# A change to a kernel

A Trainium2 kernel in Tile. Each change is traced through the code before it is run; then its result is given, and at the end why.

## The inputs

From the reference program:

~~~python
kernel_name = 'mk_adj_resnorm_d4_adj_512_b3d574'
~~~

The reference program's inputs, by name, type and shape:

~~~text
x: float32 [3327, 512]
adj: int32 [3327, 3327]
L0_gnn_W: float32 [8, 512, 64]
L0_gnn_a: float32 [8, 128]
L1_gnn_W_nb: float32 [512, 512]
L1_gnn_b_nb: float32 [512]
L1_gnn_W_line: float32 [512, 512]
L1_gnn_b_line: float32 [512]
L2_gnn_W: float32 [512, 512]
L2_gnn_a: float32 [1, 8, 128]
L3_gnn_W: float32 [512, 512]
L3_gnn_a: float32 [256, 1]
~~~

## The kernel

This version passes the check below. Parts that the changes do not touch are left out, as marked.

~~~python
from contextlib import ExitStack
import concourse.bass as bass
import concourse.tile as tile
from concourse import mybir
from concourse._compat import with_exitstack
F32 = mybir.dt.float32
F32R = mybir.dt.float32r
BF = mybir.dt.bfloat16
F8 = mybir.dt.float8e4
I32 = mybir.dt.int32
AF = mybir.ActivationFunctionType
ALU = mybir.AluOpType
# ... lines 13 to 15 left out
P = 128
# ... lines 17 to 34 left out
):
    nc = tc.nc
    N, F = x.shape
    NT = (N + P - 1) // P
# ... lines 39 to 41 left out
    NS = F // P
    HALF = NT // 2
    FW = F // 2
    assert F == 512 and NT % 2 == 0 and N < NP and NT < 32
    IW = HALF * P
    NA = (HALF + 1) // 2
    WA, WB = NA * P, IW - NA * P
    CUTS = ((0, WA // 2), (WA // 2, WA), (WA, WA + WB // 2), (WA + WB // 2, IW))
    assert WA // 2 <= 512
    PIECES = (0, 48, 72, 32)
    EARLY = 10
    QUADS = [(s, min(4, HALF - s)) for s in range(0, HALF, 4)]
# ... lines 54 to 56 left out
    qp = ctx.enter_context(tc.tile_pool(name="q", bufs=2, space=PSUM))
    ident = const.tile([P, P], F32, name="ident")
# ... lines 59 to 76 left out
    eps = const.tile([P, 1], F32, name="eps")
# ... lines 78 to 83 left out
    c1w = const.tile([P, 2, 2, 4], F32, name="c1w")
# ... lines 85 to 94 left out
    rec = const.tile([P, NT, 8], F32, name="rec")
# ... lines 96 to 101 left out
    mask_at = []
# ... lines 103 to 125 left out
        mv = pool.tile([P, 4, 2], F32, name="mv")
        rs = pool.tile([P, 4, 2], F32, name="rs")
# ... lines 128 to 140 left out
        H, D = layer.H, layer.D
        ys, xs, steps = [], [], []
        def load():
            for t in range(t0, t0 + n):
                xr = xpool.tile([P, F], F32, name="xr", tag="hb") if xpool else \
                    pool.tile([P, F], F32, name="xr", bufs=xbufs)
# ... lines 147 to 151 left out
        def divide(s):
            h = ys[s]
            ins = nc.vector.tensor_tensor(h.rearrange("p (h d) -> p h d", h=H), h.rearrange("p (h d) -> p h d", h=H),
                                          rec[:, t0 + s, :H].rearrange("p (h e) -> p h e", e=1).to_broadcast([P, H, D]),
                                          op=ALU.mult)
            if pinned and t0 > 2:
                tc.keep_in_program_order(ins)
            if layer.elu:
                e = pool.tile([P, F], F32, name="e", bufs=ebufs)
                ins = nc.scalar.activation(e, h, AF.Exp)
                if pinned and layer.li == 2 and (t0, s) == (2, 0):
                    tc.keep_in_program_order(ins)
                xs.append(e)
# ... lines 165 to 180 left out
        ys, steps = finish_steps(*a)
# ... lines 182 to 184 left out
    class Layer:
# ... lines 186 to 196 left out
            self.rc = pool.tile([P, NT, H], F32, name="rc")
            self.qc = pool.tile([P, NT, H], F32, name="qc")
            self.sc = pool.tile([P, NT, H], F32, name="sc")
            self.bi = pool.tile([P, NT, H], F32, name="bi")
        def piece_columns(self, pool):
            HS = self.HS
            self.sden = pool.tile([P, NT, 88 * HS], BF, name="sden")
            nc.gpsimd.memset(self.sden, 0.0)
            self.sm = pool.tile([P, NT, 32 * HS], BF, name="sm")
# ... lines 206 to 211 left out
                pt = ps.tile([P, FC, P], F32, name="pt")
# ... lines 213 to 217 left out
        def project2(self, pool, bank, wsb, xT, t):
            H, D = self.H, self.D
# ... lines 220 to 235 left out
        def mean(self, pool, bank, wsb):
# ... lines 237 to 239 left out
            for e in range(2):
                pm = bank(e)
                for c in range(FC):
                    nc.tensor.matmul(pm[:, :FW], xm[:, c:c + 1].to_broadcast([P, P]), wsb[:, c, e, :FW],
                                     start=c == 0, stop=c == FC - 1)
                nc.scalar.mul(ms[:, e * FW:(e + 1) * FW], pm[:, :FW], 1.0 / N)
            nc.sync.dma_start(out=self.vd[NP - 1:NP, :], in_=ms[0:1, :])
# ... lines 247 to 253 stand in the diff
            def clamp():
                ins = nc.vector.tensor_scalar(rc, rc, RCLAMP, -RCLAMP, op0=ALU.min, op1=ALU.max)
                if pinned:
                    tc.keep_in_program_order(ins)
                nc.scalar.activation(rc, rc, AF.Exp, scale=ALPHA - 1.0)
            def quad(s0, n):
                t0 = half * HALF + s0
                pr = qp.tile([P, 4 * P], F32, name="pr", tag="q")
                for s in range(n):
                    nc.tensor.transpose(pr[:H, s * P:(s + 1) * P], self.rc[:, t0 + s, :], ident)
                rr = pool.tile([H, 4 * P], F32, name="rr", tag=tag, bufs=bufs)
                nc.scalar.copy(rr[:, :n * P], pr[:H, :n * P])
                nc.sync.dma_start(out=self.rd[:, t0 * P:(t0 + n) * P], in_=rr[:, :n * P])
            def scales():
                nc.scalar.activation(qc, qc, AF.Exp, scale=1.0 - ALPHA)
                nc.vector.tensor_scalar(sc.bitcast(I32), qc.bitcast(I32), 0x7F800000, None,
                                        op0=ALU.bitwise_and)
# ... lines 271 to 304 stand in the diff
            return [r_]
        def wide_rows(self, ring, u):
            r_ = ring.pop(0)
            ring.append(r_)
            r_ = r_[0].tile([P, 2, IW], F32, name=r_[1])
            if u.wide:
                nc.gpsimd.dma_start(out=r_.rearrange("p k i -> p (k i)"), in_=self.rd[u.h:u.h + 1, :].to_broadcast([P, NP]))
            else:
                for k in range(2):
# ... lines 314 to 319 stand in the diff
            i0 = half * IW
            heads = list(range(s * HS, (s + 1) * HS))
            rb, self.first_rows = self.first_rows or self.rows(rp, half, s), None
            started, self.started = self.started, {}
            po = [po_p.tile([P, 512], F32, name=f"po{c}") for c in range(4)]
            if s == 0:
                self.pd = [po_p.tile([P, 512], F32, name=f"pd{c}") for c in range(2)]
                self.seen = set()
            pd, seen = self.pd, self.seen
            def den(j0, ys):
                def go(c, j, k, e, lhsT, rhs, w_, last):
                    kk = 2 * e + (k if HS == 2 else j % 2)
# ... lines 332 to 339 left out
                if s == (j0 // 2 % NS if HS == 2 else 0):
                    for j, c, k, e in order:
                        a_, w_ = part(c, e)
                        go(c, j0 + j, k, e, self.sm[:, j0 + j, 32 * k:32 * k + 32],
                           mask_at[0](j0 + j, i0 + a_, w_), w_, False)
                o = PIECES[s] - 8 * s
                for j, c, k, e in order:
                    a_, w_ = part(c, e)
# ... lines 348 to 371 stand in the diff
                    for k in range(HS):
                        nc.tensor.matmul(po[c][k * D:(k + 1) * D, :z - a_], vj[:, j % 2, k * D:(k + 1) * D],
                                         ts[k][:, a_:z], start=j == 0, stop=j == NT - 1)
                late.append(ys)
                if j % 4 == 0 and j > 0:
                    for j_ in (j - 4, j - 2):
                        den(j_, [late.pop(0), late.pop(0)])
                if background:
                    background.pop(0)()
                if aside:
                    aside.pop(0)()
            if ending:
# ... lines 384 to 390 stand in the diff
            by_dma = HS == 1 and not final
            for c, (a_, z) in enumerate(CUTS):
                if by_dma:
                    nc.vector.transpose(ob[:, a_:z], po[c][:, :z - a_])
                elif c or HS == 2:
                    nc.scalar.copy(ob[:, a_:z], po[c][:, :z - a_])
                else:
                    nc.vector.tensor_copy(ob[:, a_:z], po[c][:, :z - a_])
            start(1)
            t0 = half * HALF
            def transposed(s0, n):
                pt = qp.tile([P, 4, P], F32, name="pt", tag="q")
                for q in range(n):
                    nc.tensor.transpose(pt[:, q, :], ob[:, (s0 + q) * P:(s0 + q + 1) * P], ident)
                if final:
                    return final(s, s0, n, pt)
                if HS == 2 and half == 1 and s == NS - 1 and n < 4:
                    hb = vp.tile([P, n, P], F32, name="hb", tag="vj")
                elif HS == 2 and half == 1 and s == NS - 1 and s0 >= 8:
                    hb = sp.tile([P, 4, P], F32, name="hb", tag="db", bufs=1)
                else:
                    hb = sp.tile([P, 4, P], F32, name="hb")
                nc.scalar.copy(hb[:, :n], pt[:, :n])
                nc.sync.dma_start(out=hd[(t0 + s0) * P:(t0 + s0 + n) * P, s * P:(s + 1) * P]
                                  .rearrange("(t p) f -> p t f", p=P), in_=hb[:, :n])
# ... lines 416 to 431 left out
            db = sp.tile([P, WA], F32, name="db", bufs=1)
# ... lines 433 to 451 left out
                def place(eng=nc.gpsimd):
                    pes = yp.tile([P, HALF, 2, 2, NS], F32, name="pes", tag="y")
                    held.append(pes)
                    for kk in range(4):
                        q0, nq = (0, NA) if kk < 2 else (NA, HALF - NA)
                        src = dd[32 * kk:32 * kk + 32, :4 * nq].rearrange("i (q m) x -> m i q x", m=4)
                        for m in range(4):
                            ins = eng.dma_start(out=pes[32 * m:32 * m + 32, q0:q0 + nq, kk % 2]
                                                .rearrange("p q o s -> p q (o s)"), in_=src[m])
                            if end and kk + m == 0:
                                tc.keep_in_program_order(ins)
# ... lines 463 to 487 left out
            def sums():
                pe = po[0][:, :2 * HALF * H].rearrange("p (q o h) -> p q o h", q=HALF, o=2) if final else \
                    qp.tile([P, HALF, 2, H], F32, name="pe", tag="q")
                held.append(pe)
                for q in range(HALF):
                    e = int(q >= NA)
                    cc = c1[:, :, 8 * e:8 * e + 8] if HS == 2 else c1w[:, :, e, :]
                    nc.tensor.matmul(pe[:, q, :, :], db[:, (q - e * NA) * P:(q - e * NA + 1) * P], cc,
                                     start=True, stop=True)
            def reciprocals():
                pv = held[0].rearrange("p t o (k s) -> p t o k s", k=HS)
                for k in range(HS):
                    ins = nc.vector.tensor_tensor(r_[:, :, k, ss], pv[:, :, 0, k, ss], rc[:, :, k, ss], op=ALU.mult)
                    if HS == 2:
# ... lines 502 to 518 stand in the diff
                    tc.tile_pool(name="at_s", bufs=2, reuse_waits="tile") as sp, \
                    tc.tile_pool(name="at_po", bufs=1, space=PSUM, reuse_waits="tile") as po_p:
                pools = (tp, yp, vp, rp, sp, po_p)
                jobs = []
                aside = list(aside)
                self.started = {}
                units = [(half, s) for half in range(2) for s in range(NS)] + [None]
                for n, (half, s) in enumerate(units[:-1]):
                    if extra:
# ... lines 528 to 535 stand in the diff
                    f()
    class Unit:
        def __init__(self, group, pos, of, half=None, head=None):
            self.group, self.pos, self.of = group, pos, of
            self.wide, self.half, self.h = half is None, half, head
            self.slot = head // 2
            self.parity = head % 2
            self.first, self.last = pos == 0, pos == of - 1
# ... lines 544 to 552 left out
    def unit8(self, pools, n, ring, background, aside, ending=None):
        tp, yp, vp, sp, po_p = pools
        u = UNITS[n]
        D = self.D
        rb, self.first_rows = self.first_rows or self.wide_rows(ring, u), None
        po = [po_p.tile([P, 512], F32, name=f"po{c}") for c in range(4)]
# ... lines 559 to 564 left out
        pd, seen = self.pd, self.seen
        f0 = u.h * D
        FV = D if u.wide else 2 * D
# ... lines 568 to 586 left out
        def weights(j, t, y, k):
            if u.wide:
                h, to, yo, ro, m = u.h, *(a.rearrange("p k i -> p (k i)") for a in (t, y, rb)), mask_at[0](j, 0, NP)
            else:
                h, to, yo, ro, m = u.h + k, t[:, k, :], y[:, k, :], rb[:, k, :], mask_at[0](j, u.base(k), IW)
            nc.vector.scalar_tensor_tensor(to, ro, self.qc[:, j, h:h + 1], m, op0=ALU.max, op1=ALU.mult)
            nc.scalar.activation(yo, to, AF.Sigmoid, bias=self.bi[:, j, h:h + 1],
                                 scale=self.sc[:, j, h:h + 1], saturate=False)
        made = {}
        late = []
        for j in range(NT):
            if j % 2 == 0:
                vj = vp.tile([P, 2, FV], F32, name="vj")
# ... lines 600 to 623 left out
        ob = sp.tile([P, IW], F32, name="ob", bufs=1)
        for c, (a_, z) in enumerate(CUTS):
            nc.scalar.copy(ob[:, a_:z], po[c][:, :z - a_])
        def transposed(s0, n_):
            pt = qp.tile([P, 4, P], F32, name="pt", tag="q")
            for q in range(n_):
                nc.tensor.transpose(pt[:, q, :], ob[:, (s0 + q) * P:(s0 + q + 1) * P], ident)
            if end and n_ < 4:
                hb = vp.tile([P, n_, P], F32, name="hb", tag="vj")
            elif end and s0 >= 8:
                hb = sp.tile([P, 4, P], F32, name="hb", tag="db", bufs=1)
            else:
                hb = sp.tile([P, 4, P], F32, name="hb")
            nc.scalar.copy(hb[:, :n_], pt[:, :n_])
            for k in range(2 if u.wide else 1):
                w_ = D if u.wide else 2 * D
                r0 = u.base(k) + s0 * P
                nc.sync.dma_start(out=hd[r0:r0 + n_ * P, f0:f0 + w_].rearrange("(t p) f -> p t f", p=P),
                                  in_=hb[:, :n_, k * w_:(k + 1) * w_])
        nothing = lambda: None
        jobs = [nothing, nothing]
        for s0, n_ in QUADS:
# ... lines 646 to 648 left out
        slots = slice(1, NS) if u.wide else slice(0, 1)
# ... lines 650 to 652 left out
        db = sp.tile([P, WA], F32, name="db", bufs=1)
# ... lines 654 to 659 left out
            def sums():
                pe = qp.tile([P, HALF, 2, 2 * NS], F32, name="pe", tag="q")
                held.append(pe)
                for q in range(HALF):
                    e = int(q >= NA)
                    nb = WB // 2 // P
                    x_ = q * P if not e else (q - NA) // nb * (WA // 2) + (q - NA) % nb * P
                    nc.tensor.matmul(pe[:, q, :, :], db[:, x_:x_ + P], c1[:, :, 8 * e:8 * e + 8], start=True, stop=True)
# ... lines 668 to 702 left out
        held = []
        def place(pool):
            pes = pool.tile([P, HALF, 2, 2, NS], F32, name="pes", tag="pes", bufs=1)
            held.append(pes)
            for kk in range(4):
                q0, nq = (0, NA) if kk < 2 else (NA, HALF - NA)
                src = dd[32 * kk:32 * kk + 32, :4 * nq].rearrange("i (q m) x -> m i q x", m=4)
                for m in range(4):
                    ins = nc.sync.dma_start(out=pes[32 * m:32 * m + 32, q0:q0 + nq, kk % 2]
                                            .rearrange("p q o s -> p q (o s)"), in_=src[m])
                    if kk + m == 0:
                        tc.keep_in_program_order(ins)
# ... lines 715 to 727 left out
        self.late = [place, lambda pool: finish_sums()]
        return jobs
    def attention8(self, ring, extra, aside, ending):
        with tc.tile_pool(name="at_t", bufs=3, reuse_waits="tile") as tp, \
                tc.tile_pool(name="at_y", bufs=3, reuse_waits="tile") as yp, \
                tc.tile_pool(name="at_v", bufs=3, reuse_waits="tile") as vp, \
                tc.tile_pool(name="at_s", bufs=2, reuse_waits="tile") as sp, \
                tc.tile_pool(name="at_po", bufs=1, space=PSUM, reuse_waits="tile") as po_p:
# ... lines 736 to 747 left out
        i0 = q * QW
# ... lines 749 to 755 left out
        i0 = q * QW
# ... lines 757 to 761 left out
    def mask_steps(pool, pieces, lag, on_act, pinned, ahead=0):
        held = []
        def step(k):
            if k < len(pieces):
                held.append(mask_load(pool, *pieces[k], nc.scalar if k < ahead else nc.sync))
            if k >= lag:
                ins = mask_set(held[k - lag], *pieces[k - lag], on_act=(k - lag) in on_act)
                if pinned:
                    tc.keep_in_program_order(ins)
                held[k - lag] = None
        return [lambda k=k: step(k) for k in range(len(pieces) + lag)]
    def count_jobs(pool, half):
        jobs = []
        for s0, n in QUADS:
# ... lines 776 to 784 left out
            def none(i0=i0, w_=w_, held=held):
                ct = pool.tile([P, 4 * P], BF, name="ct", tag="hb")
                nc.scalar.copy(ct[:, :w_], held["p"][:, :w_])
                pn = qp.tile([P, 4 * P], F32, name="pn", tag="q")
                nc.tensor.matmul(pn[:, :w_], below, ct[:, :w_], start=True, stop=True)
                nc.vector.tensor_scalar(ct[:, :w_], pn[:, :w_], 128.0, None, op0=ALU.min)
                nc.sync.dma_start(out=ctd[:, i0:i0 + w_], in_=ct[:NT + 1, :w_])
                nb = pool.tile([P, 4 * P], F8, name="nb", tag="hb")
                nc.vector.tensor_scalar(nb[:, :w_], ct[:, :w_], 0.0, None, op0=ALU.is_equal, saturate=False)
                nc.sync.dma_start(out=mask0[P - 1:P, NT - 1, i0:i0 + w_], in_=nb[NT:NT + 1, :w_])
# ... lines 795 to 801 stand in the diff
        def start(self):
            self.early = self.pools.enter_context(tc.tile_pool(name="mk_a", bufs=1, side="right", reuse_waits="tile"))
            self.tiles = {j: self.early.tile([P, NP], F8, name=f"mk{j}") for j in range(self.FIRST)}
        def rest(self):
            pool = self.pools.enter_context(tc.tile_pool(name="mk_b", bufs=1, reuse_waits="tile"))
            for j in range(self.FIRST, NT):
                self.tiles[j] = pool.tile([P, NP], F8, name=f"mk{j}")
        def load(self, j, half, eng=nc.sync):
            hs = slice(half * IW, (half + 1) * IW)
            ins = eng.dma_start(out=self.tiles[j][:, hs], in_=md[j * P:(j + 1) * P, hs])
# ... lines 812 to 815 left out
    mask_tiles = MaskTiles()
    def sage(first, first_pool, xin, prev, nxt, wsrc, dst, ring):
# ... lines 818 to 821 left out
        RING, AHEAD, FIRST = 16, 8, 8
        with tc.tile_pool(name="sg_z", bufs=1, reuse_waits="tile") as zp, \
                tc.tile_pool(name="sg_k", bufs=1, reuse_waits="tile") as kpa, \
                tc.tile_pool(name="sg_m", bufs=2, reuse_waits="tile") as mbp, \
                tc.tile_pool(name="sg_c", bufs=3, reuse_waits="tile") as cyp:
# ... lines 827 to 874 left out
            with tc.tile_pool(name="sa_w", bufs=1, reuse_waits="tile") as wp, \
                    tc.tile_pool(name="sa", bufs=2, reuse_waits="tile") as fp, \
                    tc.tile_pool(name="sa_t", bufs=2, reuse_waits="tile") as sp, \
# ... lines 878 to 883 left out
                    pt = ps.tile([P, FC, P], F32, name="pt")
# ... lines 885 to 915 left out
                        pt = ps.tile([P, FC, P], F32, name="pt")
# ... lines 917 to 945 left out
            with tc.tile_pool(name="sb_w", bufs=1, reuse_waits="tile") as wp, \
                    tc.tile_pool(name="sb_k", bufs=1, reuse_waits="tile") as kpb, \
                    tc.tile_pool(name="sb", bufs=1, reuse_waits="tile") as sp, \
                    tc.tile_pool(name="sb_ps", bufs=1, space=PSUM, reuse_waits="tile") as ps, \
                    tc.tile_pool(name="sb_pk", bufs=1, space=PSUM, reuse_waits="tile") as pkp:
# ... lines 951 to 978 left out
                for b in range(len(blocks)):
                    t0, i0 = blocks[b]
                    for s in range(G):
# ... lines 982 to 993 left out
                        if t0 + s == 0:
                            tc.keep_in_program_order(nc.vector.tensor_copy(
                                wsb[:, :, :, FW:], wa[nxt.li].rearrange("p c (e h) -> p c e h", e=2)))
                        y = output(acc, t0 + s)
                        held = {}
                        def job1(y=y, t=t0 + s, held=held):
                            held["xT"] = nxt.project1(sp, ps, y, t, t < NT - 2)
                        def job2(t=t0 + s, held=held):
# ... lines 1002 to 1007 stand in the diff
                            mask_tiles.load(j, 0, nc.gpsimd)
                        nxt.first_rows = nxt.wide_rows(ring, UNITS[0])
                while jobs:
                    jobs.pop(0)()
                nxt.mean(sp, bank, wsb)
    def third(first):
        with tc.tile_pool(name="col3", bufs=1) as cp:
            rp = mask_tiles.early.tile([P, 2, IW], F32, name="rba")
            L3.columns(cp)
            L3.more_columns(cp)
            sums = ExitStack()
            L3.piece_columns(sums.enter_context(tc.tile_pool(name="more3", bufs=1, side="right")))
            with tc.tile_pool(name="p_w", bufs=1, reuse_waits="tile") as wp, \
                    tc.tile_pool(name="p", bufs=3, reuse_waits="tile") as pp, \
                    tc.tile_pool(name="p_f", bufs=2, reuse_waits="tile") as fp, \
                    tc.tile_pool(name="p_ps", bufs=2, space=PSUM, reuse_waits="tile") as ps:
# ... lines 1024 to 1038 left out
                for t0 in range(0, NT, 2):
                    ys = ahead
# ... lines 1041 to 1043 left out
                    for s, y in enumerate(ys):
                        t = t0 + s
                        store_tile(x3, y, t, nc.sync)
                        xT = L3.project1(pp, ps, y, t)
                        if s == 0 and groups:
                            ahead, steps = groups.pop(0)
                            for f in steps:
                                f()
                        if pend:
                            L3.project2(pp, bank, wsb, *pend)
                        pend = (xT, t)
# ... lines 1055 to 1061 stand in the diff
                L3.project2(pp, bank, wsb, *pend)
                L3.mean(pp, bank, wsb)
            with tc.tile_pool(name="f3", bufs=2) as fp, tc.tile_pool(name="f4", bufs=1) as gp:
                g = gp.tile([P, HALF, F], F32, name="g")
                st = gp.tile([P, HALF, 2, 6], F32, name="st4")
                mv = gp.tile([P, HALF, 2], F32, name="mv4")
                rs = gp.tile([P, HALF, 2], F32, name="rs4")
                FB = F - P
# ... lines 1070 to 1072 left out
                def later(s):
                    jobs = []
                    if s == 0:
                        jobs += [none] * 12
                        for t0 in range(0, HALF, 2):
                            ys, steps = finish_steps(fp, x3, L3, t0, min(2, HALF - t0), 2, together=True)
# ... lines 1079 to 1094 left out
                def first_slots(q0, n):
                    y = g[:, q0:q0 + n, :2 * P]
                    xe = []
                    def divide():
                        xr = fp.tile([P, 2, 2 * P], F32, name="xr")
                        nc.gpsimd.dma_start(out=xr[:, :n], in_=x3[(HALF + q0) * P:(HALF + q0 + n) * P, :2 * P]
                                            .rearrange("(q p) f -> p q f", p=P))
                        for q in range(q0, q0 + n):
                            yq = g[:, q, :2 * P].rearrange("p (h d) -> p h d", d=P)
                            nc.vector.tensor_tensor(yq, yq, rec[:, HALF + q, :2].rearrange("p (h e) -> p h e", e=1)
                                                    .to_broadcast([P, 2, P]), op=ALU.mult)
                        e = fp.tile([P, 2, 2 * P], F32, name="e")
                        nc.scalar.activation(e[:, :n], y, AF.Exp)
                        xe.extend((xr, e))
                    def add():
                        xr, e = xe
                        nc.vector.scalar_tensor_tensor(xr[:, :n], e[:, :n], 1.0, xr[:, :n], op0=ALU.min, op1=ALU.add)
                        nc.vector.scalar_tensor_tensor(y, y, 0.0, xr[:, :n], op0=ALU.max, op1=ALU.add)
                    return [divide, add]
                def final(s, q0, n, pt):
                    qs = slice(q0, q0 + n)
                    if s < 2:
# ... lines 1117 to 1171 stand in the diff
        layer.sm1 = a.rearrange("p c x -> p (c x)")[:, :4 * HALF].rearrange("p (t o k) -> p t o k", o=2, k=2)
    fin0 = ExitStack()
    f0 = fin0.enter_context(tc.tile_pool(name="fin0", bufs=1, side="right"))
    with tc.tile_pool(name="mask0", bufs=1, reuse_waits="tile") as mp0, \
            tc.tile_pool(name="col0", bufs=1) as cp, \
            tc.tile_pool(name="at_r0", bufs=1, reuse_waits="tile") as rp:
        ring = [(rp, "rba")]
        mask0 = mp0.tile([P, NT, NP], F8, name="mask")
# ... lines 1180 to 1183 left out
        with tc.tile_pool(name="p_w", bufs=1, reuse_waits="tile") as wp, \
                tc.tile_pool(name="p", bufs=3, reuse_waits="tile") as pp, \
                tc.tile_pool(name="p_r", bufs=8, reuse_waits="tile") as rw0, \
                tc.tile_pool(name="p_ps", bufs=2, space=PSUM, reuse_waits="tile") as ps:
# ... lines 1188 to 1221 left out
            for t in range(1, NT):
# ... lines 1223 to 1228 left out
                if t == HALF + 1:
                    L0.prepare(pp, 0)
                    L0.cut(pp, 0)
                if t == NT - 6:
                    L0.first_rows = L0.wide_rows(ring, UNITS[0])
            L0.project2(pp, bank, wsb, *pend)
            for f in msteps:
                f()
# ... lines 1237 to 1244 stand in the diff
                jobs = []
                for li, wT, a in ((2, w2T, a2), (3, w3T, a3)):
                    held = {}
                    jobs += [lambda k=k, li=li, wT=wT, a=a, held=held:
                             attend(f0, "h", wa[li], wT, a, k, held) for k in range(FC)]
                return jobs
            if n == 3:
                return [lambda t=t: tc.keep_in_program_order(
# ... lines 1253 to 1255 left out
        rest = ExitStack()
        rawp = rest.enter_context(tc.tile_pool(name="raw", bufs=2))
        ring.insert(0, (rest.enter_context(tc.tile_pool(name="at_s0", bufs=1, reuse_waits="tile")), "rbb"))
# ... lines 1259 to 1263 left out
        attention8(L0, ring, first_jobs, [lambda n=n: some(n) for n in range(len(msteps) * 3 // 4 + 1)],
                     ending=lambda sp: ends.extend(finish(f0, x, L0, 0, 2, 2, nc.sync, None, sp)))
        rest.close()
    with tc.tile_pool(name="col2", bufs=1) as cp:
# ... lines 1268 to 1271 left out
        with tc.tile_pool(name="fin2", bufs=1, side="right") as f2:
            ends = []
            mask_at[0] = mask_tiles.at
            mask_tiles.rest()
            with tc.tile_pool(name="at_r2", bufs=1, reuse_waits="tile") as rp, \
                    tc.tile_pool(name="more2", bufs=1, reuse_waits="tile") as mp:
                ring.insert(0, (rp, "rbb"))
# ... lines 1279 to 1286 stand in the diff
                        mask_tiles.load(j + mask_tiles.FIRST, 0)
                    mask_tiles.load(j, 1)
                attention8(L2, ring, second_jobs, [lambda j=j: reload(j) for j in range(NT)],
                           ending=lambda sp: ends.extend(finish(f2, x2, L2, 0, 2, 2, nc.sync, None, sp, 1)))
            third(ends)
        mask_tiles.pools.close()
def _layout(inputs):
# ... lines 1294 to 1318 left out
    arrays, args = {}, []
# ... lines 1320 to 1329 left out
~~~

## The check

Each version is built for the chip and then run in the instruction-level simulator with its race detector on. The run must end, and the outputs must be finite and agree with the reference within bounds. A version can fail by a data race, a semaphore race, a deadlock, NaN or inf, wrong values, a read of memory that it has not written, or a refusal by the build. The simulator fills memory that was never written with NaN and refuses most reads of bytes that still belong to an earlier tile. Tile gives a tile its slot at its first write; tiles of one tag take their slots in the order in which the code first writes them, while other ready work may be reordered; a deadlock over slots is found when the kernel is built.

## Change 1, to the kernel above

~~~diff
--- before.py
+++ after.py
@@ -247,7 +247,7 @@
         def prepare(self, *args, **kwargs):
             for f in self.prepare_steps(*args, **kwargs):
                 f()
-        def prepare_steps(self, pool, half, tag="rr", bufs=2, pinned=False):
+        def prepare_steps(self, pool, half, tag="rr", bufs=2, pinned=False, early=False):
             H = self.H
             ts = slice(half * HALF, (half + 1) * HALF)
             rc, qc, sc, bi = (a[:, ts, :] for a in (self.rc, self.qc, self.sc, self.bi))
@@ -271,34 +271,52 @@
                 nc.vector.reciprocal(sc, sc)
                 nc.vector.tensor_scalar(sc, sc, STEP, None, op0=ALU.mult)
                 nc.vector.scalar_tensor_tensor(bi, qc, -1.0, sc, op0=ALU.mult, op1=ALU.mult)
-            return [clamp] + [lambda s0=s0, n=n: quad(s0, n) for s0, n in QUADS] + [scales]
-        def cut(self, pool, half, tag="pc", bufs=1, pinned=False):
-            H = self.H
+            quads = [lambda s0=s0, n=n: quad(s0, n) for s0, n in QUADS]
+            if early:
+                return [lambda: [clamp(), scales()]] + quads
+            return [clamp] + quads + [scales]
+        def cut(self, *args, **kwargs):
+            for f in self.cut_steps(*args, **kwargs):
+                f()
+        def cut_steps(self, pool, half, tag="pc", bufs=1, pinned=False, casts=None):
+            H, HS = self.H, self.HS
             ts = slice(half * HALF, (half + 1) * HALF)
             qc, dc = self.qc[:, ts, :], self.dc[:, ts, :]
-            pc = pool.tile([P, HALF, H, 8], BF, name="pc", tag=tag, bufs=bufs)
-            nc.gpsimd.memset(pc, 0.0)
-            rest = pool.tile([P, HALF, H], F32, name="rest", bufs=1)
-            for c0 in (0, 3):
+            held = []
+            cast = nc.scalar.copy if casts else nc.vector.tensor_copy
+            def chain(c0):
+                if not c0:
+                    pc = pool.tile([P, HALF, H, 8], BF, name="pc", tag=tag, bufs=bufs)
+                    nc.gpsimd.memset(pc, 0.0)
+                    held.extend((pc, pool.tile([P, HALF, H], F32, name="rest", bufs=1)))
+                pc, rest = held
                 if c0:
                     nc.vector.tensor_tensor(dc, dc, qc, op=ALU.mult)
-                ins = nc.vector.tensor_copy(pc[:, :, :, c0], dc)
-                if pinned:
+                ins = cast(pc[:, :, :, c0], dc)
+                if pinned and not casts:
                     tc.keep_in_program_order(ins)
-                nc.vector.tensor_tensor(rest, dc, pc[:, :, :, c0], op=ALU.subtract)
-                nc.vector.tensor_copy(pc[:, :, :, c0 + 1], rest)
+                ins = nc.vector.tensor_tensor(rest, dc, pc[:, :, :, c0], op=ALU.subtract)
+                if pinned and casts:
+                    tc.keep_in_program_order(ins)
+                cast(pc[:, :, :, c0 + 1], rest)
                 nc.vector.tensor_tensor(rest, rest, pc[:, :, :, c0 + 1], op=ALU.subtract)
-                nc.vector.tensor_copy(pc[:, :, :, c0 + 2], rest)
-            HS = self.HS
-            sv = self.sden.rearrange("p t (k x) -> p t k x", k=HS)
-            for s_ in range(NS):
-                o = PIECES[s_]
-                nc.vector.tensor_copy(sv[:, ts, :, o:o + 6], pc[:, :, s_ * HS:(s_ + 1) * HS, :6])
-            for k in range(HS):
-                m = self.sm[:, ts, 32 * k:32 * k + 32].rearrange("p t (s c) -> p t s c", c=8)
-                for c0, f in ((0, -0.5), (3, -1.0)):
-                    nc.vector.tensor_scalar(m[:, :, :, c0:c0 + 3], pc[:, :, k::HS, c0:c0 + 3], f, None,
-                                            op0=ALU.mult)
+                cast(pc[:, :, :, c0 + 2], rest)
+            def place():
+                pc = held[0]
+                sv = self.sden.rearrange("p t (k x) -> p t k x", k=HS)
+                for s_ in range(NS):
+                    o = PIECES[s_]
+                    (nc.vector.tensor_copy if casts is None else nc.scalar.copy)(
+                        sv[:, ts, :, o:o + 6], pc[:, :, s_ * HS:(s_ + 1) * HS, :6])
+                for k in range(HS):
+                    m = self.sm[:, ts, 32 * k:32 * k + 32].rearrange("p t (s c) -> p t s c", c=8)
+                    for c0, f in ((0, -0.5), (3, -1.0)):
+                        if casts is None:
+                            nc.vector.tensor_scalar(m[:, :, :, c0:c0 + 3], pc[:, :, k::HS, c0:c0 + 3], f, None,
+                                                    op0=ALU.mult)
+                        else:
+                            nc.scalar.mul(m[:, :, :, c0:c0 + 3], pc[:, :, k::HS, c0:c0 + 3], f)
+            return [lambda: chain(0), lambda: chain(3), place]
         def rows(self, rp, half, s):
             r_ = rp[:, s % 2, :]
             nc.gpsimd.dma_start(out=r_, in_=self.rd[s:s + 1, half * IW:(half + 1) * IW].to_broadcast([P, IW]))
@@ -314,6 +332,16 @@
                     nc.gpsimd.dma_start(out=r_[:, k, :], in_=self.rd[2 * u.slot + k:2 * u.slot + k + 1,
                                                                      u.half * IW:(u.half + 1) * IW].to_broadcast([P, IW]))
             return r_
+        def weights(self, tp, yp, j, h, rb, i0, lo=0, w=IW, pinned=False):
+            t = tp.tile([P, IW], F32, name="t")
+            ins = nc.vector.scalar_tensor_tensor(t[:, :w], rb[:, lo:lo + w], self.qc[:, j, h:h + 1],
+                                                 mask_at[0](j, i0 + lo, w), op0=ALU.max, op1=ALU.mult)
+            if pinned:
+                tc.keep_in_program_order(ins)
+            y = yp.tile([P, IW], F8, name="y")
+            nc.scalar.activation(y[:, :w], t[:, :w], AF.Sigmoid, bias=self.bi[:, j, h:h + 1],
+                                 scale=self.sc[:, j, h:h + 1], saturate=False)
+            return t, y
         def unit(self, pools, half, s, background, aside, final=None, ending=None, following=None):
             H, D, HS = self.H, self.D, self.HS
             tp, yp, vp, rp, sp, po_p = pools
@@ -348,24 +376,14 @@
                     go(c, j0 + j, k, e, self.sden[:, j0 + j, 88 * k + o:88 * k + o + 32],
                        ys[j][k][:, a_:a_ + w_], w_,
                        s == NS - 1 or final is not None and s > 0)
-            def weights(j, k, rb=rb, h0=heads[0], i0=i0, pinned=False):
-                h = h0 + k
-                t = tp.tile([P, IW], F32, name="t")
-                ins = nc.vector.scalar_tensor_tensor(t, rb[k], self.qc[:, j, h:h + 1],
-                                                     mask_at[0](j, i0, IW), op0=ALU.max, op1=ALU.mult)
-                if pinned:
-                    tc.keep_in_program_order(ins)
-                y = yp.tile([P, IW], F8, name="y")
-                nc.scalar.activation(y, t, AF.Sigmoid, bias=self.bi[:, j, h:h + 1],
-                                     scale=self.sc[:, j, h:h + 1], saturate=False)
-                return t, y
             late = []
             for j in range(NT):
                 if j % 2 == 0:
                     vj = vp.tile([P, 2, P], F32, name="vj")
                     nc.sync.dma_start(out=vj, in_=self.vd[j * P:(j + 2) * P, s * P:(s + 1) * P]
                                       .rearrange("(t p) f -> p t f", p=P))
-                ts, ys = zip(*([started.pop(j)] if j in started else [weights(j, k) for k in range(HS)]))
+                ts, ys = zip(*([started.pop(j)] if j in started else
+                               [self.weights(tp, yp, j, heads[k], rb[k], i0) for k in range(HS)]))
                 if following and j == HALF:
                     self.first_rows = self.rows(rp, *following)
                 for c, (a_, z) in enumerate(CUTS):
@@ -384,7 +402,8 @@
                 ending(sp)
             def start(j):
                 if following:
-                    self.started[j] = weights(j, 0, self.first_rows, following[1], following[0] * IW, True)
+                    self.started[j] = self.weights(tp, yp, j, following[1], self.first_rows[0], following[0] * IW, 0,
+                                                   WA if following == (1, NS - 1) else IW, True)
             start(0)
             den(NT - 2, late)
             ob = sp.tile([P, IW], F32, name="ob", bufs=1)
@@ -502,17 +521,89 @@
                         tc.keep_in_program_order(ins)
                     nc.vector.tensor_tensor(r_[:, :, k, ss], pv[:, :, 1, k, ss], r_[:, :, k, ss], op=ALU.add)
                 nc.vector.reciprocal(rec[:, t0:t0 + HALF, hs], rec[:, t0:t0 + HALF, hs])
-            if not final:
-                return jobs[:2] + [sums, nothing, reciprocals] + jobs[2:]
-            take = []
-            def step(k):
-                if k < len(QUADS):
-                    take.append(transposed(*QUADS[k]))
-            jobs = [lambda: step(0), lambda: step(1), sums, reciprocals]
-            for k in range(len(QUADS)):
-                jobs += [lambda k=k: take[k](), lambda k=k: step(k + 2)]
+            return jobs[:2] + [sums, nothing, reciprocals] + jobs[2:]
+        def last_unit(self, pools, background, aside, slots):
+            tp, yp, vp, rp, sp, po_p = pools
+            s = NS - 1
+            rb = self.first_rows[0]
+            started, self.started = self.started, {}
+            po = [po_p.tile([P, 512], F32, name=f"po{c}") for c in range(4)]
+            pd, seen = self.pd, self.seen
+            ob = sp.tile([P, IW], F32, name="ob", bufs=1)
+            o = PIECES[s] - 8 * s
+            db = None
+            for e, (lo, w) in enumerate(((0, WA), (WA, WB))):
+                wc, nq = w // 2, w // P
+                def den(j0, ys):
+                    for c in range(2):
+                        for j in (0, 1):
+                            kk = 2 * e + j
+                            assert (kk, c) in seen
+                            nc.tensor.matmul(pd[c][32 * kk:32 * kk + 32, :wc], self.sden[:, j0 + j, o:o + 32],
+                                             ys[j][:, c * wc:(c + 1) * wc], start=False, skip_group_check=True,
+                                             stop=j0 == NT - 2)
+                late = []
+                for j in range(NT):
+                    if j % 2 == 0:
+                        vj = vp.tile([P, 2, P], F32, name="vj")
+                        nc.sync.dma_start(out=vj, in_=self.vd[j * P:(j + 2) * P, s * P:(s + 1) * P]
+                                          .rearrange("(t p) f -> p t f", p=P))
+                    t, y = started.pop(j) if not e and j in started else self.weights(tp, yp, j, s, rb, IW, lo, w)
+                    for c in range(2):
+                        nc.tensor.matmul(po[2 * e + c][:, :wc], vj[:, j % 2, :], t[:, c * wc:(c + 1) * wc],
+                                         start=j == 0, stop=j == NT - 1)
+                    late.append(y)
+                    if j % 4 == 0 and j > 0:
+                        for j_ in (j - 4, j - 2):
+                            den(j_, [late.pop(0), late.pop(0)])
+                    if background:
+                        background.pop(0)()
+                    if aside:
+                        aside.pop(0)()
+                den(NT - 2, late)
+                if db is None:
+                    db = sp.tile([P, WA], F32, name="db", bufs=1)
+                    nc.gpsimd.memset(db[64:, :], 0.0)
+                for c in range(2):
+                    (nc.scalar.copy if c or not e else nc.vector.tensor_copy)(
+                        ob[:, lo + c * wc:lo + (c + 1) * wc], po[2 * e + c][:, :wc])
+                for c in range(2):
+                    (nc.scalar.copy if c else nc.vector.tensor_copy)(
+                        db[64 * e:64 * e + 64, c * wc:(c + 1) * wc], pd[c][64 * e:64 * e + 64, :wc])
+                r_, rc = (a[:, HALF + e * NA:HALF + e * NA + nq, s] for a in (rec, self.rc))
+                pe = po[2 * e][:, :2 * nq * NS].rearrange("p (q o h) -> p q o h", q=nq, o=2)
+                quads = [(q, min(4, e * NA + nq - q)) for q in range(e * NA, e * NA + nq, 4)]
+                def transposed(k):
+                    if k >= len(quads):
+                        return
+                    q0, n = quads[k]
+                    pt = qp.tile([P, 4, P], F32, name="pt", tag="q")
+                    for q in range(n):
+                        nc.tensor.transpose(pt[:, q, :], ob[:, (q0 + q) * P:(q0 + q + 1) * P], ident)
+                    takes.append(slots(q0, n, pt, e))
+                def sums():
+                    for q in range(nq):
+                        nc.tensor.matmul(pe[:, q, :, :], db[:, q * P:(q + 1) * P], c1w[:, :, e, :], start=True, stop=True)
+                def reciprocals():
+                    nc.vector.tensor_tensor(r_, pe[:, :, 0, s], rc, op=ALU.mult)
+                    nc.vector.tensor_tensor(r_, pe[:, :, 1, s], r_, op=ALU.add)
+                    nc.vector.reciprocal(r_, r_)
+                takes = []
+                jobs = [lambda: transposed(0), lambda: transposed(1), sums, reciprocals]
+                for k in range(len(quads)):
+                    jobs += [lambda k=k: takes[k][0](), lambda k=k: transposed(k + 2)]
+                if e == 0:
+                    while background:
+                        background.pop(0)()
+                    while aside:
+                        aside.pop(0)()
+                    jobs = [lambda: None, lambda: transposed(0), lambda: [sums(), transposed(1)], lambda: None, reciprocals,
+                            lambda: [f() for t in takes for f in t[:2]]] + \
+                        [lambda k=k, i=i: takes[k][i]() for k in range(len(quads)) for i in (2, 3)]
+                    background.extend(jobs + [lambda k=k: [f() for f in takes[k][4:]] for k in range(len(quads))])
+                    background.extend(slots(0, nq, None, 2))
             return jobs
-        def attention(self, rp, extra=None, aside=(), later=None, final=None, ending=None):
+        def attention(self, rp, extra=None, aside=(), later=None, final=None, slots=None):
             with tc.tile_pool(name="at_t", bufs=3 * self.HS, reuse_waits="tile") as tp, \
                     tc.tile_pool(name="at_y", bufs=7, reuse_waits="tile") as yp, \
                     tc.tile_pool(name="at_v", bufs=3, reuse_waits="tile") as vp, \
@@ -528,8 +619,10 @@
                         jobs += extra(sp, half, s)
                     if later and half == 1:
                         aside += later(s)
-                    jobs += self.unit(pools, half, s, jobs, aside, final if half else None,
-                                      ending if (half, s) == (1, NS - 1) else None, units[n + 1])
+                    if (half, s) == (1, NS - 1):
+                        jobs += self.last_unit(pools, jobs, aside, slots)
+                        break
+                    jobs += self.unit(pools, half, s, jobs, aside, final if half else None, None, units[n + 1])
                 while jobs:
                     jobs.pop(0)()
                 for f in aside:
@@ -795,7 +888,7 @@
             jobs += [lambda f=counts: f(0, NT), none]
         return jobs
     class MaskTiles:
-        FIRST = 3
+        FIRST = 2
         def __init__(self):
             self.pools = ExitStack()
             self.tiles = {}
@@ -1002,6 +1095,8 @@
                             nxt.project2(sp, bank, wsb, held["xT"], t)
                             if t == HALF - 1:
                                 side.extend(nxt.prepare_steps(sp, 0, "xT", 1))
+                                nxt.first_cut = nxt.cut_steps(mask_tiles.early, 0, "pc", 1, False, False)
+                                side.extend((nxt.first_cut.pop(0), nxt.first_cut.pop(0)))
                         jobs += [job1, job2]
                     if b == len(blocks) - 2:
                         for j in range(mask_tiles.FIRST):
@@ -1055,7 +1150,7 @@
                         if t == HALF + 1:
                             L3.prepare(pp, 0)
                             L3.first_rows = L3.rows(rp, 0, 0)
-                            L3.cut(pp, 0)
+                            L3.cut(pp, 0, "pc", 1, False, True)
                     if t0 == 0:
                         L3.project2(pp, bank, wsb, *pend)
                         pend = None
@@ -1117,55 +1212,67 @@
                         nc.vector.tensor_copy(g[:, qs, s * P:(s + 1) * P], pt[:, :n])
                         return
                     y = g[:, qs, s * P:(s + 1) * P]
-                    held = {}
-                    def divide():
-                        held["h"] = fp.tile([P, 4, P], F32, name="h", bufs=2) if q0 < 8 or s < NS - 1 else \
-                            fp.tile([P, n, P], F32, name=f"h{q0}", bufs=1)
-                        return nc.vector.tensor_tensor(held["h"][:, :n], pt[:, :n], rec[:, HALF + q0:HALF + q0 + n, s:s + 1]
-                                                       .to_broadcast([P, n, P]), op=ALU.mult)
-                    def exp():
-                        held["e"] = fp.tile([P, 4, P], F32, name="e") if q0 < 8 or s < NS - 1 else \
-                            fp.tile([P, n, P], F32, name=f"e{q0}", bufs=1)
-                        return nc.scalar.activation(held["e"][:, :n], held["h"][:, :n], AF.Exp)
-                    def add1():
-                        return nc.vector.scalar_tensor_tensor(y, held["e"][:, :n], 1.0, y, op0=ALU.min, op1=ALU.add)
-                    def add2():
-                        return nc.vector.scalar_tensor_tensor(y, held["h"][:, :n], 0.0, y, op0=ALU.max, op1=ALU.add)
-                    if s == NS - 1:
-                        lasts.append((q0, n, exp, add1, add2))
-                        return lambda: keep(divide())
-                    divide()
-                    exp()
-                    add1()
-                    add2()
-                lasts = []
-                keep = tc.keep_in_program_order
-                L3.attention(rp, lambda pool, half, s: [lambda: L3.prepare(fp, 1, "xr", 2), lambda: L3.cut(fp, 1, "e", 2)]
-                             if (half, s) == (0, 0) else [], later=later, final=final)
-                def scale(q0, n):
-                    qs = slice(q0, q0 + n)
-                    keep(nc.vector.reciprocal(rs[:, qs, 0], rs[:, qs, 0]))
-                    keep(nc.vector.scalar_tensor_tensor(rs[:, qs, 1], mv[:, qs, 0], -1.0, rs[:, qs, 0],
-                                                        op0=ALU.mult, op1=ALU.mult))
-                    for q in range(q0, q0 + n):
+                    h = fp.tile([P, 4, P], F32, name="h", bufs=2)
+                    nc.vector.tensor_tensor(h[:, :n], pt[:, :n], rec[:, HALF + q0:HALF + q0 + n, s:s + 1]
+                                            .to_broadcast([P, n, P]), op=ALU.mult)
+                    e = fp.tile([P, 4, P], F32, name="e")
+                    nc.scalar.activation(e[:, :n], h[:, :n], AF.Exp)
+                    nc.vector.scalar_tensor_tensor(y, e[:, :n], 1.0, y, op0=ALU.min, op1=ALU.add)
+                    nc.vector.scalar_tensor_tensor(y, h[:, :n], 0.0, y, op0=ALU.max, op1=ALU.add)
+                def scale(q0, n, keep, split):
+                    def factors():
+                        qs = slice(q0, q0 + n)
+                        keep(nc.vector.reciprocal(rs[:, qs, 0], rs[:, qs, 0]))
+                        keep(nc.vector.scalar_tensor_tensor(rs[:, qs, 1], mv[:, qs, 0], -1.0, rs[:, qs, 0],
+                                                            op0=ALU.mult, op1=ALU.mult))
+                    def one(q):
                         y = g[:, q, :]
-                        if q % 2 == 1:
+                        if q % 2 == split:
                             keep(nc.scalar.activation(y, y, AF.Identity, bias=rs[:, q, 1:2], scale=rs[:, q, 0:1]))
                         else:
                             keep(nc.vector.tensor_scalar(y, y, rs[:, q, 0:1], rs[:, q, 1:2], op0=ALU.mult, op1=ALU.add))
                         store(y, HALF + q, q)
-                for _, _, exp, _, _ in lasts:
-                    keep(exp())
-                for k, (q0, n, _, add1, add2) in enumerate(lasts):
-                    keep(add1())
-                    keep(add2())
-                    for q in range(q0, q0 + n):
+                    return [factors] + [lambda q=q: one(q) for q in range(q0, q0 + n)]
+                def slots(q0, n, pt, e):
+                    keep = tc.keep_in_program_order if e == 1 else lambda ins: ins
+                    qs = slice(q0, q0 + n)
+                    if e == 2:
+                        return [lambda: nc.scalar.activation(rs[:, qs, 0], mv[:, qs, 1], AF.Sqrt, bias=eps)] + \
+                            scale(q0, n, keep, 1)
+                    y = g[:, qs, (NS - 1) * P:]
+                    h = fp.tile([P, 4, P], F32, name="h", bufs=2)
+                    ex = fp.tile([P, 4, P], F32, name="e")
+                    def divide():
+                        keep(nc.vector.tensor_tensor(h[:, :n], pt[:, :n], rec[:, HALF + q0:HALF + q0 + n, NS - 1:NS]
+                                                     .to_broadcast([P, n, P]), op=ALU.mult))
+                    def exp():
+                        keep(nc.scalar.activation(ex[:, :n], h[:, :n], AF.Exp))
+                    def add1():
+                        keep(nc.vector.scalar_tensor_tensor(y, ex[:, :n], 1.0, y, op0=ALU.min, op1=ALU.add))
+                    def add2():
+                        keep(nc.vector.scalar_tensor_tensor(y, h[:, :n], 0.0, y, op0=ALU.max, op1=ALU.add))
+                    def stats(q):
                         keep(nc.vector.bn_stats(out=st[:, q, 1, :], in_=g[:, q, FB:]))
                         keep(nc.vector.bn_aggr(out=mv[:, q, :], in_=st[:, q, :, :]))
+                    parts = [divide, exp, add1, add2] + [lambda q=q: stats(q) for q in range(q0, q0 + n)]
+                    if e == 1:
+                        lasts.append((q0, n, parts))
+                    return parts
+                lasts = []
+                L3.attention(rp, lambda pool, half, s: [lambda: L3.prepare(fp, 1, "xr", 2), lambda: L3.cut(fp, 1, "e", 2)]
+                             if (half, s) == (0, 0) else [], later=later, final=final, slots=slots)
+                keep = tc.keep_in_program_order
+                for _, _, parts in lasts:
+                    parts[1]()
+                for k, (q0, n, parts) in enumerate(lasts):
+                    for f in parts[2:]:
+                        f()
                     keep(nc.scalar.activation(rs[:, q0:q0 + n, 0], mv[:, q0:q0 + n, 1], AF.Sqrt, bias=eps))
                     if k > 0:
-                        scale(*lasts[k - 1][:2])
-                scale(*lasts[-1][:2])
+                        for f in scale(*lasts[k - 1][:2], keep, 1):
+                            f()
+                for f in scale(*lasts[-1][:2], keep, 1):
+                    f()
                 sums.close()
     L0, L2, L3 = Layer(0, 8, False), Layer(2, 8, True), Layer(3, 4, True)
     for layer, a in ((L0, xsum), (L2, wa[2])):
@@ -1237,8 +1344,8 @@
             L0.mean(pp, bank, wsb)
         def first_jobs(pool, n):
             if n == 0:
-                return [lambda: None] * 2 + [lambda: L0.prepare(f0, 1, "h", 2, True), lambda: L0.cut(f0, 1, "h", 2, True)] + \
-                    count_jobs(pool, 0)
+                parts, cuts = L0.prepare_steps(f0, 1, "h", 2, True, True), L0.cut_steps(f0, 1, "h", 2, True, True)
+                return [lambda: None] * 2 + parts + cuts + count_jobs(pool, 0)
             if n == 1:
                 return count_jobs(pool, 1)
             if n == 2:
@@ -1279,8 +1386,8 @@
                 L2.piece_columns(mp)
                 def second_jobs(pool, n):
                     if n == 0:
-                        return [lambda: L2.cut(mp, 0, "pc", 1, True)] + [lambda: None] * 2 + \
-                            [lambda: L2.prepare(mp, 1, "rr", 1, True), lambda: L2.cut(mp, 1, "pc", 1, True)]
+                        parts, cuts = L2.prepare_steps(mp, 1, "rr", 1, True, True), L2.cut_steps(mask_tiles.early, 1, "pc", 1, True, True)
+                        return [L2.first_cut.pop()] + [lambda: None] * 2 + parts + cuts
                     return []
                 def reload(j):
                     if j + mask_tiles.FIRST < NT:
~~~

### Trace

1. Hunks in order.
- `prepare_steps` gains `early`: clamp and scales run before the quads.
- `cut` becomes `cut_steps` (`chain(0)`, `chain(3)`, `place`) with `casts` choosing the engine; it touches `pc`, `rest`, `sden`, `sm`.
- `weights` becomes a method with `lo`, `w`, writing `t[:, :w]` and `y[:, :w]`.
- `start` passes `WA` as the width for the unit before the last.
- New `last_unit` splits the last unit into columns `WA` and `WB`, with `po`, `pd`, `db`, `ob` and `takes`.
- `attention` calls it.
- `FIRST` goes from 3 to 2.
- L2's first cut moves into `sage` with pool `mask_tiles.early`.
- L3's cut uses `casts=True`.
- `final`, `scale` and `slots` are rewritten over `fp` tags `h` and `e`, `g`, `st`, `mv`, `rs`, `lasts`.
- `first_jobs` and `second_jobs` spread their steps.

2. `early`: does a quad need data that `scales` overwrites? `scales` writes `qc`, `sc` and `bi`; `quad` reads `self.rc`, which of these steps only `clamp` writes, and `clamp` still comes first. Closed.

3. `cut_steps`: `chain(0)` fills `held` with `pc` and `rest`, then `chain(3)` multiplies `dc` by `qc`, then `place` reads `held[0]`. In `sage` the two chains follow `prepare_steps`, whose last step is `scales`, so `qc` is already the exponential. Two `pop(0)` leave `[place]`, and `L2.first_cut.pop()` takes it. With `casts=False` the test `casts is None` is false, so `nc.scalar.copy` and `nc.scalar.mul` are used, SBUF to SBUF, legal for that engine. The second `pc` of tag `pc` in `early` (bufs 1) is first written after the first one's `place`. No slot cycle here.

4. Deadlines in L0: if one job goes per j, clamp and scales run at 2, quads follow (one per entry of `QUADS`), then the three cut steps. The `weights` for j = HALF and the later `den` come after that if HALF is about 11. The popping loop of `unit8` is left out, and so are the reads behind `made`; nothing printed contradicts it. For `FIRST = 2`, `reload(j)` loads tile j + 2 half 0, two ahead of its own index. Space: one NP-byte tile leaves `early`, while `pc` and `rest` enter it; the total cannot be formed.

5. `weights` as method: `started[j]` holds `(t, y)` of width `WA`; `last_unit` pops it only when `not e`, where it reads up to `2 * wc`, which is `WA`. For e = 1 each j writes `w = WB` columns and reads `2 * wc = WB`. Every column read is written.

6. `last_unit`, `db`: e = 0 memsets `db[64:]` and copies `pd` into rows 0 to 63. At e = 1 rows 64 to 127 get `WB` columns, and sums reads `nq * P = WB`. Rows are all written before use. `pe` overlays `po[2 * e]` after the copies into `ob`; Tile orders that access.

7. The functions `transposed`, `sums` and `reciprocals` are defined inside `for e, (lo, w) in enumerate(...)`, but the e = 0 set goes to `background.extend(jobs + ...)` and runs later, from `background.pop(0)()` in the j loop of e = 1. Which values do their free names hold then? They bind to variables of `last_unit`, read at call time. `e` is 1 from the loop header, and `wc, nq = w // 2, w // P` has already been reassigned. `pe`, `r_`, `rc`, `quads` and `takes` are reassigned only after the j loop, so these still belong to e = 0. No default such as `e=e` appears on any of the three.

8. Numbers, taking HALF = 11: NA = 6, WA = 768, WB = 640. For e = 0 `quads` is `[(0, 4), (4, 2)]`. The job list is 6 + 4 + 2, plus `slots(0, 6, None, 2)` with 1 + 1 + 6 entries, 20 in all. They run within the 22 trips of e = 1. So `sums` runs `range(5)` instead of 6, with `c1w[:, :, 1, :]` against a `db` whose rows 64 and up are zero: the wrong half's columns. That alone would spoil `rec`. The values matter only if the build gets through.

9. `transposed(0)` at that time calls `slots(0, 4, pt, 1)`, because `e` is 1. Inside `slots`, `keep = tc.keep_in_program_order if e == 1`, and `if e == 1: lasts.append((q0, n, parts))`. So the two first-half quads are pinned and also enter `lasts`. After the j loop, e = 1's own quads `(6, 4)` and `(10, 1)` append two more. `lasts` has four entries instead of two.

10. Slots of tag `h` in `fp`: `h = fp.tile([P, 4, P], F32, name="h", bufs=2)`. Call them h0, h1 (first half), h2, h3 (second half). First writes are the `divide` calls: h0 and h1 inside the job `[f() for t in takes for f in t[:2]]`, then h2 from the returned jobs as `takes[0][0]()`. With two slots, h2's divide must wait until h0 or h1 is released. Tag `e` has the pool's bufs 2 and four tiles too.

11. When is h0 released? After its last accessor. Following `L3.attention`, the tail runs `for _, _, parts in lasts: parts[1]()` and then `parts[2:]`. For entry 0 this runs `exp` reading h0 and `add2` reading h0 a second time, traced after h2's divide. Could the scheduler move them forward? `add2` on VectorE for h0 goes through `keep` = `tc.keep_in_program_order`, as does h2's `divide` on VectorE, since both came from `slots(..., 1)`. Program order puts h2's divide first. So the divide waits for h0's slot, the slot waits for `add2` of h0, and `add2` is held behind the divide. That is a cycle over a slot.

12. Does the cycle depend on HALF = 11? It needs two quads in the first part and at least one in the second, which NA from 5 to 8 gives; `WA // 2 <= 512` bounds NA by 8, and the kernel's `s0 >= 8` quad with n < 4 implies HALF above 8. The cycle stands.

13. Weighing: the late-bound `e` gives wrong sums (zeros, hence infinities) and also the doubled `lasts`. The values would show only in a run, whereas the slot cycle is met at the build, on every schedule, because both ends are pinned. A space refusal through `mk_b` cannot be shown. The forecast is a deadlock found when the kernel is built.

Verdict before the run: it deadlocks (chance of passing: 4 in 100).

### Result

The version deadlocked.

~~~text
DeadlockException: Deadlock detected!
Tile h_22164 (needed by I-22180, InstTensorTensor from kernel.py::1246) is waiting for a slot of tag 'h' (without tag= or offset=, a tile's tag is its name) of pool 'f3' (bufs=2); all of that tag's slots are held by h_21879, h_21899.
If the tiles on a line above must be live at the same time, raise bufs= for their tag or give some of them another tag.
  line 1433, in kernel: with tile.TileContext(nc) as tc:
~~~

## Trying a fix

Steps 7 and 9 to 11 found this fault: I-22180 is likely h2's `divide` on h_22164, while h_21879 and h_21899 are h0 and h1 of pool 'f3'. The repair must fix `e` and `nq` at each `def`, before `e = 1` rebinds them.

~~~diff
--- before.py
+++ after.py
@@ -574,5 +574,5 @@
                 pe = po[2 * e][:, :2 * nq * NS].rearrange("p (q o h) -> p q o h", q=nq, o=2)
                 quads = [(q, min(4, e * NA + nq - q)) for q in range(e * NA, e * NA + nq, 4)]
-                def transposed(k):
+                def transposed(k, e=e):
                     if k >= len(quads):
                         return
@@ -582,5 +582,5 @@
                         nc.tensor.transpose(pt[:, q, :], ob[:, (q0 + q) * P:(q0 + q + 1) * P], ident)
                     takes.append(slots(q0, n, pt, e))
-                def sums():
+                def sums(e=e, nq=nq):
                     for q in range(nq):
                         nc.tensor.matmul(pe[:, q, :, :], db[:, q * P:(q + 1) * P], c1w[:, :, e, :], start=True, stop=True)
~~~

With `e` fixed at 0, the first half's quads stay unpinned and out of `lasts`, so h0 and h1 finish before h2 is divided, and `sums` covers all of `NA`. The other late names stay valid while the queued jobs end inside the second j loop: 20 jobs against 22 trips if HALF is 11. Remaining risks are a smaller HALF, SBUF space, or a value fault in left-out code. Chance of passing: 86 in 100.

The patched version passed the check.

The run confirms that fixing `e` in `transposed` closes the slot cycle; the patched version was not run on a chip. The patch cures the fault for the check and gives up no part of the change. "must fix `e` and `nq` at each `def`" overstates it: `nq`, and `e` in `sums`, serve the values and not the cycle, and no run tested them alone. `takes`, `quads`, `pe`, `r_` and `rc` stay late-bound, which is right only while the queued jobs end before the second trip reassigns them.

## Why change 1 failed

The rule that decides the case is Python's: a free name of a closure is read at the call. The wait for a slot of a full tag is in the message; that here the pinned `add2` of h0 stays behind the pinned divide of h2 is read from the name `keep_in_program_order`.

Before the change, `lasts` also kept work for a pinned tail, but a last-slot quad with `q0 >= 8` had tiles of its own, `name=f"h{q0}", bufs=1`, so the two slots of `h` served the other quads. The whole last unit also ran before its closing jobs, with no second trip to rebind their names.

On a chip. The build stops while the instructions are being ordered, so no program exists and nothing reaches a chip.

The trace in hindsight. The forecast of the trace was right. Steps 7, 9 and 11 decided it, and they hold. The count of step 8 holds for HALF 11: 6 + 4 + 2 + 8 = 20 jobs within 22 trips.

The second fault, `sums` with the second trip's `nq` and `e`, is real in the code. Its effect on values was never run, and the patched version lacks it. "zeros, hence infinities" in step 13 rests on the left-out contents of `c1w`. HALF = 11 is a guess; the printed shape of `x` gives NT = 26 and HALF = 13, with 21 jobs within 26 trips.

Step 12 joins two branches: `n < 4` is tested first, so the `s0 >= 8` branch is reached only with n of 4. Step 4 rests on the left-out job loop of `unit8`. The pass of the patched version, which keeps the rest of the change, settles the space doubt of step 4.

To carry over. When a loop queues closures that run in a later trip, list each free name and its value at call time. Then check whether a changed branch pins work or extends a tile's life beyond its tag's slots.
